# A change to a kernel

A Trainium2 kernel in raw Bass. Each change is traced through the code before it is run; then its result is given, and at the end why.

## The inputs

From the reference program:

~~~python
kernel_name = 'mk_cond_resid_d1_seqx_r2_26c2ff'
_drawn_inputs = setup_inputs
def setup_inputs(seed: int=0):
    np.random.seed(seed)
    _w = jnp.asarray
    def _rec_inputs():
        import jax
        import jax.numpy as jnp
        _rk = jax.random.key(seed)
        x = -0.000125 + 0.9999 * jax.random.normal(jax.random.fold_in(_rk, 1), (32, 512, 512), jnp.float32)
        _lenS = 512 - jax.random.randint(jax.random.fold_in(_rk, 7), (32,), 0, max(1, 512 // 4) + 1, jnp.int32)
        _lenS2 = 512 - jax.random.randint(jax.random.fold_in(_rk, 8), (32,), 0, max(1, 512 // 4) + 1, jnp.int32)
        cond_1024 = -0.00493535 + 1.00056 * jax.random.normal(jax.random.fold_in(_rk, 11), (32, 512), jnp.float32)
        return (x, cond_1024)
    x, cond_1024 = _rec_inputs()
    def _L0_cond_setup():
        import jax, jax.numpy as jnp
        import numpy as np
        import math
        N, T, D, H = (64, 256, 512, 512)
        def lstm_forward(x, h0, Wx, Wh, b):
            Hd = h0.shape[1]
            xW = jnp.einsum('ntd,dg->ntg', x, Wx) + b
            c0 = jnp.zeros_like(h0)
            def step(carry, xw_t):
                prev_h, prev_c = carry
                a = xw_t + prev_h @ Wh
                i = jax.nn.sigmoid(a[:, :Hd])
                f = jax.nn.sigmoid(a[:, Hd:2 * Hd])
                o = jax.nn.sigmoid(a[:, 2 * Hd:3 * Hd])
                g = jnp.tanh(a[:, 3 * Hd:])
                next_c = f * prev_c + i * g
                next_h = o * jnp.tanh(next_c)
                return ((next_h, next_c), next_h)
            (_, _), hs = jax.lax.scan(step, (h0, c0), jnp.swapaxes(xW, 0, 1))
            return jnp.swapaxes(hs, 0, 1)
        key = jax.random.key(seed)
        k1, k2, k3, k4 = jax.random.split(key, 4)
        x = jax.random.normal(k1, (N, T, D), dtype=jnp.float32)
        h0 = jax.random.normal(k2, (N, H), dtype=jnp.float32)
        Wx = jax.random.normal(k3, (D, 4 * H), dtype=jnp.float32) / math.sqrt(D)
        Wh = jax.random.normal(k4, (H, 4 * H), dtype=jnp.float32) / math.sqrt(H)
        b = jnp.zeros((4 * H,), dtype=jnp.float32)
        return {'x': x, 'h0': h0, 'Wx': Wx, 'Wh': Wh, 'b': b}
    _L0_cond_all = _L0_cond_setup()
    _L0_cond_in = {k: v for k, v in _L0_cond_all.items() if k in ('Wx', 'Wh', 'b')}
    del _L0_cond_all
    return {'x': x, 'cond_1024': cond_1024, 'L0_cond_Wx': _L0_cond_in['Wx'], 'L0_cond_Wh': _L0_cond_in['Wh'], 'L0_cond_b': _L0_cond_in['b']}
def setup_inputs(seed=0):
    import zlib
    import numpy as np
    out = dict(_drawn_inputs(seed))
    spreads = {'L0_cond_b': (0.0, 0.1)}
    factors = {}
    for name, (base, spread) in spreads.items():
        noise = np.random.default_rng([zlib.crc32(name.encode()), seed]).standard_normal(out[name].shape)
        drawn = base * np.exp(spread * noise) if base else spread * noise
        out[name] = jnp.asarray(drawn.astype(out[name].dtype))
    for name, factor in factors.items():
        out[name] = (out[name] * factor).astype(out[name].dtype)
    return out
~~~

## The kernel

This version passes the check below. Parts that the changes do not touch are left out, as marked.

~~~python
from contextlib import ExitStack
import numpy as np
import concourse.bass as bass
from concourse import mybir
F32 = mybir.dt.float32
F32R = mybir.dt.float32r
F16 = mybir.dt.float16
I32 = mybir.dt.int32
ALU = mybir.AluOpType
ACT = mybir.ActivationFunctionType
AX = mybir.AxisListType
def lstm_residual(nc, x, h0, Wx, Wh, bias, out):
    B, T, D = x.shape
    H = h0.shape[1]
    G = 4 * H
    P = 128
    NJ = H // P
    C = P
    NCH = D // P
    L = 32
    ZW = 4 * C
    HW = ZW // 2
    TB = P // B
    NB = T // TB
    NQ = T // 2
    BODY = 2
    NF = 7
    MANT = 23
    EXP_ONE = 127
    TOP_X = 12
    TOP_H = 14
    H_TOP = 12
    LOW_FIELD = EXP_ONE - 30
    ctx = ExitStack()
    with ctx:
        def sb(name, shape, dt=F32):
            return ctx.enter_context(nc.sbuf_tensor(name, shape, dt))
        def bank(name):
            return ctx.enter_context(nc.psum_tensor(name, [P, 512], F32))
        def sem(name):
            return ctx.enter_context(nc.semaphore(name))
        wx_hi = sb("wx_hi", [P, NF, 2, NJ * HW], F16)
        wx_lo = sb("wx_lo", [P, NF, 2, NJ * HW], F16)
        wh_hi = sb("wh_hi", [P, NCH, G], F16)
        wh_lo = sb("wh_lo", [P, NCH, G], F16)
        wx_raw = sb("wx_raw", [P, NCH, G])
        wh_raw = sb("wh_raw", [P, NCH, G])
        t1 = sb("t1", [P, 2, G // 2])
        t3 = sb("t3", [P, 2, G // 2])
        bias_bc = sb("bias_bc", [P, ZW])
        bias_d = sb("bias_d", [P, HW])
        x_in = sb("x_in", [P, 2, TB, C])
        x_abs = sb("x_abs", [P, TB * C], F16)
        x_T = sb("x_T", [P, NCH, TB, B])
        forms = sb("forms", [P, 2, 16, 2 * B])
# ... lines 56 to 59 left out
        x_res = sb("x_res", [P, 2, TB, C])
        y = sb("y", [P, 2, TB, C])
        h0_in = sb("h0_in", [P, C])
        h0_T = sb("h0_T", [P, NCH, B])
        act = sb("act", [P, ZW])
        gc = sb("gc", [P, 2, 2, C // 2])
        igfc = sb("igfc", [P, 2, 2, C // 2])
# ... lines 67 to 69 left out
        h_lo = sb("h_lo", [P, C], F16)
        hT_hi = sb("hT_hi", [P, NCH, B], F16)
        hT_lo = sb("hT_lo", [P, NCH, B], F16)
        wmax4 = sb("wmax4", [P, 2, NCH])
        wmax = sb("wmax", [P, 2])
        wmax_all = sb("wmax_all", [P, 2])
        wfield = sb("wfield", [P, 2], I32)
        wfield_c = sb("wfield_c", [P, 2], I32)
        w_scale = sb("w_scale", [P, 2], I32)
        zs_of_x = sb("zs_of_x", [P, 1])
        zs_of_h = sb("zs_of_h", [P, 1])
        scale_mul = sb("scale_mul", [P, 4], I32)
        scale_add = sb("scale_add", [P, 4], I32)
        xmax = sb("xmax", [P, 1])
        xmax_all = sb("xmax_all", [P, 2])
        xfield = sb("xfield", [P, 1], I32)
        xfield_n = sb("xfield_n", [P, 1], I32)
        zs = sb("zs", [P, 1], I32)
        scales = sb("scales", [P, 2, 4], I32)
        h_scale = sb("h_scale", [P, 1])
        Z = [bank(f"Z{s}") for s in range(TB)]
        run = [bank(f"run{e}") for e in range(2)]
        extra = [bank(f"extra{e}") for e in range(2)]
        wx_loaded = [sem(f"wx_loaded{ch}") for ch in range(NCH)]
        wh_loaded = [sem(f"wh_loaded{ch}") for ch in range(NCH)]
        bias_loaded = sem("bias_loaded")
        h0_loaded = sem("h0_loaded")
        x_loaded = [sem("x_loaded0"), sem("x_loaded1")]
        res_loaded = [sem("res_loaded0"), sem("res_loaded1")]
        y_stored = [sem("y_stored0"), sem("y_stored1")]
        t1_made = sem("t1_made")
        t2_made = sem("t2_made")
        t3_made = sem("t3_made")
        t4_made = sem("t4_made")
        wx_hi_cut = sem("wx_hi_cut")
        wx_lo_cut = sem("wx_lo_cut")
        wh_hi_cut = sem("wh_hi_cut")
        wh_lo_cut = sem("wh_lo_cut")
        wmax4_done = sem("wmax4_done")
        wh_summed = sem("wh_summed")
        wmax_done = sem("wmax_done")
        wmax_shared = sem("wmax_shared")
        wfield_done = sem("wfield_done")
        wfield_c_done = sem("wfield_c_done")
        w_scale_done = sem("w_scale_done")
        tables_done = sem("tables_done")
        h0_turned = sem("h0_turned")
        zeros_set = sem("zeros_set")
        c_cleared = sem("c_cleared")
        bias_d_done = sem("bias_d_done")
# ... lines 120 to 127 left out
        h_scale_set = sem("h_scale_set")
        z_unscale_set = sem("z_unscale_set")
        x_turned = sem("x_turned")
        x_scaled = sem("x_scaled")
# ... lines 132 to 139 left out
        raw_done = sem("raw_done")
# ... lines 141 to 154 left out
        z_done = sem("z_done")
# ... lines 156 to 164 left out
        x_view = x.rearrange("b t (j c) -> j b t c", j=NJ)
        out_view = out.rearrange("b t (j c) -> j b t c", j=NJ)
        wx_view = Wx.rearrange("(j ch l) g -> ch j l g", j=NJ, ch=NCH)
        wh_view = Wh.rearrange("(j ch l) g -> ch j l g", j=NJ, ch=NCH)
        bias_view = bias.rearrange("(g j c) -> j g c", g=4, j=NJ)
        h0_view = h0.rearrange("b (j c) -> j b c", j=NJ)
        HC = C // 2
        HG = G // 2
        W_ORDER = ((0, "B11"), (1, "B21"), (4, "T1"), (5, "T2"), (6, "T3"), (2, "B22"), (3, "T4"))
        W_PLACE = {k: place for place, (k, _) in enumerate(W_ORDER)}
        def half(tile, a):
            return tile[:, a * HC:(a + 1) * HC]
        def half_gates(tile, a):
            return tile.rearrange("p (g a c) -> p a g c", g=4, a=2)[:, a]
        def by_tile(w):
            return w.rearrange("p (g j c) -> p j g c", g=4, j=NJ)
        def half_by_tile(w):
            return w.rearrange("p (g j c) -> p j g c", g=2, j=NJ)
        def w_block(k, n):
            return wx_raw[:, 2 * k:2 * k + 2, n * HG:(n + 1) * HG]
        w_form = (w_block(0, 0), w_block(1, 0), w_block(1, 1), w_block(1, 0), t1, w_block(0, 1), t3)
        x_form = ((0, 0), (1, 0), (3, 1), (1, 1), (2, 0), (2, 1), (3, 0))
        def form(r, f, odd):
            return forms[:, r, 4 * f:4 * f + 4, odd * B:(odd + 1) * B]
        def forms_of_pair(r, e):
            return forms[:, r].rearrange("p (k e) s -> p e k s", e=2)[:, e]
        def x_scale(r):
            return scales[:, r, 0:1].bitcast(F32)
        def z_scale(r):
            return scales[:, r, 2:3].bitcast(F32)
        FIRST_PAIR = TB // 2
        def nth(q):
            return q - (FIRST_PAIR - 1)
        def taken(q):
            return (not isinstance(q, int) or q >= FIRST_PAIR) and within(q, NQ)
        def load_weights(engine, raw, view, loaded, tiles):
            for ch in range(NCH):
                for j in tiles:
                    engine.dma_start(raw[L * j:L * j + L, ch], view[ch, j]).then_inc(loaded[ch], 16)
        TURNS = (0, 2, 1, 3)
        def started(value):
            return not isinstance(value, int) or value > 0
        def first(n):
            return isinstance(n, int) and n == 0
        def within(value, end):
            return not isinstance(value, int) or value < end
# ... lines 211 to 222 left out
        def _(sp):
            def load_x(n, r):
                for j in range(NJ):
                    sp.dma_start(x_in[L * j:L * j + B, r], x_view[j, :, bass.ds(n * TB, TB), :]).then_inc(x_loaded[r], 16)
            def load_res(n, r):
                for j in range(NJ):
                    sp.dma_start(x_res[L * j:L * j + B, r], x_view[j, :, bass.ds(n * TB, TB), :]).then_inc(res_loaded[r], 16)
            load_x(0, 0)
            for j in range(NJ):
                sp.dma_start(bias_bc[L * j:L * j + B].rearrange("p (g c) -> p g c", g=4),
                             bias_view[j].partition_broadcast(B)).then_inc(bias_loaded, 16)
            load_weights(sp, wx_raw, wx_view, wx_loaded, TURNS)
            for j in range(NJ):
                sp.dma_start(h0_in[L * j:L * j + B], h0_view[j]).then_inc(h0_loaded, 16)
            load_x(1, 1)
            load_weights(sp, wh_raw, wh_view, wh_loaded, TURNS)
            load_res(0, 0)
            for n in range(3):
                sp.wait_ge(x_turned, n + 1)
# ... lines 242 to 267 left out
        def _(pe):
            def add(out, lhsT, rhs, last=False):
                return nc.tensor.matmul(out, lhsT, rhs, start=False, stop=last, skip_group_check=True)
# ... lines 271 to 275 left out
                mm.then_inc(banks_opened, 1)
            pe.wait_ge(bias_placed, TB)
            pe.wait_ge(x_turned, 1)
            for ch in range(NCH):
                pe.wait_ge(wx_loaded[ch], 16 * NJ)
                raw = by_tile(wx_raw[:, ch])
                for s in range(TB):
                    for j in range(NJ):
                        mm = add(Z[s][L * j:L * j + B, :], x0_T[:, ch, s, :], raw[:, j])
                mm.then_inc(raw_done, 1)
            pe.wait_ge(h0_turned, 1)
            for ch in range(NCH):
                pe.wait_ge(wh_loaded[ch], 16 * NJ)
                raw = by_tile(wh_raw[:, ch])
                for j in range(NJ):
                    mm = add(Z[0][L * j:L * j + B, :], h0_T[:, ch, :], raw[:, j], ch == NCH - 1)
            mm.then_inc(z_done, 1)
            def product(k, q, e, b, col, chunks=(0, 1)):
                f, odd = x_form[k]
                if isinstance(q, int) and q == FIRST_PAIR:
                    pe.wait_ge(wx_lo_cut, 2 * W_PLACE[k] + 2)
                for cp in chunks:
                    for xp, wp in ((x_hi, wx_hi), (x_hi, wx_lo), (x_lo, wx_hi)):
                        for j in range(NJ):
                            mm = add(b[L * j:L * j + B, col * HW:(col + 1) * HW], xp[:, e, 2 * f + cp, odd * B:(odd + 1) * B],
                                     half_by_tile(wp[:, k, cp])[:, j])
                return mm
# ... lines 303 to 363 left out
        def _(sc):
            def sum_of_x(n, r, count):
                sc.wait_ge(x_loaded[r], 16 * NJ * count)
                if started(n):
                    sc.wait_ge(xmax_shared, n)
                nc.scalar.activation(x_abs[:, :], x_in[:, r].rearrange("p t c -> p (t c)"), ACT.Abs,
                                     accum_out=xmax[:, :]).then_inc(xmax_done, 1)
            def scale_x(n, r):
                sc.wait_ge(x_turned, n + 1)
                sc.wait_ge(scales_done, n + 1)
                if started(n - 2):
                    sc.wait_ge(x_lo_cut, nth(2 * n - 3))
                nc.scalar.activation(forms[:, r, 0:8].rearrange("p k s -> p (k s)"),
                                     x_T[:, :, :, :].rearrange("p ch t b -> p (ch t b)"), ACT.Copy,
                                     scale=x_scale(r)).then_inc(x_scaled, 1)
            def cut_x_hi(q, n, r, e):
                sc.wait_ge(s4_done, n)
                if started(nth(q - 2)):
                    sc.wait_ge(slot_done, nth(q - 2))
                nc.scalar.activation(x_hi[:, e], forms_of_pair(r, e), ACT.Copy).then_inc(x_hi_cut, 1)
# ... lines 384 to 406 left out
            def set_z_unscale(n, r):
                sc.wait_ge(scales_done, n + 1)
                sc.sem_inc(scales_seen, 1)
                sc.reg_load(z_unscale, scales[0:1, r, 3:4]).then_inc(z_unscale_set, 1)
            def gates(t, s):
                scale = 1.0 if isinstance(t, int) and t == 0 else z_unscale
                for a in range(2):
                    nc.scalar.activation(half_gates(act, a)[:, 0:2], half_gates(Z[s], a)[:, 0:2],
                                         ACT.Sigmoid, scale=scale).then_inc(gates_done, 1)
                    nc.scalar.activation(gc[:, a, 0], half_gates(Z[s], a)[:, 3],
                                         ACT.Tanh, scale=scale).then_inc(gates_done, 1)
                nc.scalar.activation(act[:, 2 * C:3 * C], Z[s][:, 2 * C:3 * C],
                                     ACT.Sigmoid, scale=scale).then_inc(gates_done, 1)
            def tanh_of_c(t):
                for a in range(2):
                    sc.wait_ge(c_done, 2 * t + 1 + a)
                    nc.scalar.activation(half(tanh_c, a), gc[:, a, 1], ACT.Tanh).then_inc(gates_done, 1)
            sc.wait_ge(c_cleared, 1)
            nc.scalar.activation(tanh_c[:, 0:1], gc[:, 0, 1, 0:1], ACT.Sigmoid)
            sc.wait_ge(bias_loaded, 16 * NJ)
            sc.wait_ge(banks_opened, 8)
            for s in range(TB):
                nc.scalar.activation(Z[s][:, :], bias_bc[:, :], ACT.Copy).then_inc(bias_placed, 1)
            sum_of_x(0, 0, 1)
            sc.wait_ge(w_scale_done, 1)
            def cut_wx_hi(place):
                k, name = W_ORDER[place]
                made = {"T1": t1_made, "T2": t2_made, "T3": t3_made, "T4": t4_made}.get(name)
                for cp in range(2):
                    if made is not None:
                        sc.wait_ge(made, cp + 1)
                    nc.scalar.activation(wx_hi[:, k, cp], w_form[k][:, cp], ACT.Copy,
                                         scale=w_scale[:, 0:1].bitcast(F32)).then_inc(wx_hi_cut, 1)
            def cut_wh_hi(ch):
                nc.scalar.activation(wh_hi[:, ch], wh_raw[:, ch], ACT.Copy,
                                     scale=w_scale[:, 1:2].bitcast(F32)).then_inc(wh_hi_cut, 1)
            def sum_of_wh(ch):
                sc.wait_ge(wh_loaded[ch], 16 * NJ)
                nc.scalar.activation(wh_lo[:, ch], wh_raw[:, ch], ACT.Abs, accum_out=wmax4[:, 1, ch:ch + 1]).then_inc(wh_summed, 1)
            def scale_raw(s):
                sc.wait_ge(raw_done, NCH)
                sc.wait_ge(scales_done, 1)
                nc.scalar.activation(Z[s][:, :], Z[s][:, :], ACT.Copy, scale=z_scale(0)).then_inc(z_scaled, 1)
            for ch in range(NCH):
                cut_wx_hi(ch)
                if ch == 1:
                    sum_of_x(1, 1, 1)
                sum_of_wh(ch)
            cut_wx_hi(4)
            sc.wait_ge(w_scale_done, 2)
            cut_wh_hi(0)
            scale_x(1, 1)
            scale_raw(1)
            cut_wh_hi(1)
            cut_x_hi(2, 1, 1, 0)
            set_run(2, 0, 1)
            set_extra(2, 0, 1)
            sc.wait_ge(z_done, 1)
            gates(0, 0)
            cut_wh_hi(2)
            tanh_of_c(0)
            cut_wh_hi(3)
            scale_raw(2)
            scale_raw(3)
            set_z_unscale(0, 0)
            sum_of_x(2, 0, 2)
            cut_wx_hi(5)
            cut_wx_hi(6)
            def block(i, n, r):
                for s in range(TB):
                    if not first(n) or s > 0:
# ... lines 478 to 521 left out
        def _(v):
            def turn_x(n, r, count):
                v.wait_ge(x_loaded[r], 16 * NJ * count)
                if started(n - 1):
                    v.wait_ge(x_scaled, n - 1)
                x_turn = x0_T if isinstance(n, int) and n == 0 else x_T
                nc.vector.transpose(x_turn[:, :, :, :].rearrange("p ch t b -> p t ch b"),
                                    x_in[:, r].rearrange("p t (ch l) -> p t ch l", ch=NCH)).then_inc(x_turned, 1)
            def first_forms(n, r):
                v.wait_ge(x_scaled, n)
                if isinstance(n, int) and n == 1:
                    v.wait_ge(raw_done, NCH)
                nc.vector.tensor_tensor(form(r, 2, 0), form(r, 0, 1), form(r, 1, 1), ALU.add).then_inc(s1_done, 1)
                nc.vector.tensor_tensor(form(r, 3, 0), form(r, 0, 0), form(r, 0, 1), ALU.subtract).then_inc(s3_done, 1)
# ... lines 536 to 568 left out
            def scale_block(n, r):
                field_of_sum(n, r)
                negate_field(n)
                scale_of_z(n)
                scales_of_block(n, r)
            def set_h_scale(n, r):
                v.wait_ge(scales_done, n + 1)
                nc.vector.tensor_copy(h_scale[:, :], scales[:, r, 1:2].bitcast(F32)).then_inc(h_scale_set, 1)
                v.wait_ge(h_scale_set, n + 1)
            def largest_wx(ch):
                v.wait_ge(wx_loaded[ch], 16 * NJ)
                nc.vector.tensor_reduce(wmax4[:, 0, ch:ch + 1], wx_raw[:, ch], AX.X, ALU.max,
                                        apply_absolute_value=True).then_inc(wmax4_done, 1)
            def largest_weight(k):
                v.wait_ge((wmax4_done, wh_summed)[k], NCH)
                nc.vector.tensor_reduce(wmax[:, k:k + 1], wmax4[:, k], AX.X, ALU.max).then_inc(wmax_done, 1)
            def weight_scale(k):
                top = (TOP_X, TOP_H)[k]
                v.wait_ge(wmax_shared, k + 1)
                nc.vector.tensor_scalar(wfield[:, k:k + 1], wmax_all[:, k:k + 1].bitcast(I32), 255 << MANT, None,
                                        ALU.bitwise_and).then_inc(wfield_done, 1)
                v.wait_ge(wfield_done, k + 1)
                nc.vector.tensor_scalar(wfield_c[:, k:k + 1], wfield[:, k:k + 1], float(LOW_FIELD << MANT), None,
                                        ALU.max).then_inc(wfield_c_done, 1)
                v.wait_ge(wfield_c_done, k + 1)
                nc.vector.tensor_scalar(w_scale[:, k:k + 1], wfield_c[:, k:k + 1], -1.0,
                                        float((2 * EXP_ONE + top) << MANT), ALU.mult, ALU.add).then_inc(w_scale_done, 1)
            def make_t1(cp):
                v.wait_ge(wx_loaded[cp], 16 * NJ)
                nc.vector.tensor_tensor(t1[:, cp], w_block(0, 1)[:, cp], w_block(0, 0)[:, cp], ALU.subtract).then_inc(t1_made, 1)
            def make_t3(cp):
                v.wait_ge(wx_loaded[2 + cp], 16 * NJ)
                nc.vector.tensor_tensor(t3[:, cp], w_block(1, 1)[:, cp], w_block(0, 1)[:, cp], ALU.subtract).then_inc(t3_made, 1)
            def make_t2(cp):
                v.wait_ge(raw_done, cp + 1)
                v.wait_ge(t1_made, cp + 1)
                v.wait_ge(t3_made, cp + 1)
                nc.vector.tensor_tensor(w_block(0, 1)[:, cp], t3[:, cp], w_block(0, 0)[:, cp], ALU.add).then_inc(t2_made, 1)
            def make_t4(cp):
                v.wait_ge(raw_done, 2 + cp + 1)
                v.wait_ge(t2_made, cp + 1)
                v.wait_ge(wx_lo_cut, 2 * W_PLACE[1] + cp + 1)
                nc.vector.tensor_tensor(w_block(1, 0)[:, cp], w_block(1, 0)[:, cp], w_block(0, 1)[:, cp],
                                        ALU.subtract).then_inc(t4_made, 1)
            def cut_wx_lo(place):
                k, _ = W_ORDER[place]
                for cp in range(2):
                    v.wait_ge(wx_hi_cut, 2 * place + cp + 1)
                    nc.vector.scalar_tensor_tensor(wx_lo[:, k, cp], w_form[k][:, cp], w_scale[:, 0:1].bitcast(F32),
                                                   wx_hi[:, k, cp], ALU.mult, ALU.subtract).then_inc(wx_lo_cut, 1)
            def cut_wh_lo(ch):
                v.wait_ge(wh_hi_cut, ch + 1)
                nc.vector.scalar_tensor_tensor(wh_lo[:, ch], wh_raw[:, ch], w_scale[:, 1:2].bitcast(F32),
                                               wh_hi[:, ch], ALU.mult, ALU.subtract).then_inc(wh_lo_cut, 1)
            def constant_tables():
                nc.vector.memset(scale_mul[:, 0:3], 1).then_inc(tables_done, 1)
                nc.vector.memset(scale_mul[:, 3:4], -1).then_inc(tables_done, 1)
                nc.vector.memset(scale_add[:, 2:3], 0).then_inc(tables_done, 1)
                nc.vector.memset(scale_add[:, 3:4], (2 * EXP_ONE) << MANT).then_inc(tables_done, 1)
            def scale_tables():
                v.wait_ge(w_scale_done, 2)
                nc.vector.tensor_scalar(zs_of_x[:, :], w_scale[:, 0:1], float((EXP_ONE + TOP_X) << MANT), None,
                                        ALU.add).then_inc(tables_done, 1)
                nc.vector.tensor_scalar(zs_of_h[:, :], w_scale[:, 1:2], float(H_TOP << MANT), None,
                                        ALU.add).then_inc(tables_done, 1)
                nc.vector.tensor_scalar(scale_add[:, 0:2], w_scale[:, :], -1.0, float(EXP_ONE << MANT),
                                        ALU.mult, ALU.add).then_inc(tables_done, 1)
                v.wait_ge(tables_done, 7)
            def prepare():
                nc.vector.memset(hT_hi[:, 0, :], 0.0).then_inc(zeros_set, 1)
                nc.vector.memset(x_lo[:, 0], 0.0).then_inc(zeros_set, 1)
                nc.vector.memset(gc[:, :, 1], 0.0).then_inc(c_cleared, 1)
                constant_tables()
                turn_x(0, 0, 1)
                v.wait_ge(bias_loaded, 16 * NJ)
                nc.vector.tensor_tensor(bias_d[:, :], bias_bc[:, HW:], bias_bc[:, 0:HW], ALU.subtract).then_inc(bias_d_done, 1)
                for ch in range(NCH):
                    largest_wx(ch)
                    if ch < 2:
                        make_t1(ch)
                    if ch == 2:
                        make_t3(0)
                largest_weight(0)
                make_t3(1)
                v.wait_ge(h0_loaded, 16 * NJ)
                nc.vector.transpose(h0_T[:, :, :], h0_in[:, :].rearrange("p (ch l) -> p ch l", ch=NCH)).then_inc(h0_turned, 1)
                weight_scale(0)
                make_t2(0)
                cut_wx_lo(0)
                make_t2(1)
                turn_x(1, 1, 1)
                cut_wx_lo(1)
                cut_wx_lo(2)
                cut_wx_lo(3)
                largest_weight(1)
                make_t4(0)
                make_t4(1)
                weight_scale(1)
                scale_tables()
                scale_block(0, 0)
                scale_block(1, 1)
                set_h_scale(0, 0)
                cut_wx_lo(4)
                cut_wh_lo(0)
                first_forms(1, 1)
                last_forms(1, 1)
                cut_wh_lo(1)
                cut_x_lo(2, 1, 0)
            def high_part_of_h(t, a):
                v.wait_ge(gates_done, 7 * t + 6 + a)
                nc.vector.scalar_tensor_tensor(half(h_hi, a), half_gates(act, a)[:, 2], h_scale[:, :], half(tanh_c, a),
                                               ALU.mult, ALU.mult).then_inc(h_hi_done, 1)
            def turn_high_part(t, a):
                v.wait_ge(h_hi_done, 2 * t + 1 + a)
                nc.vector.transpose(hT_hi[:, NCH // 2 * a:NCH // 2 * (a + 1), :],
                                    half(h_hi, a).rearrange("p (ch l) -> p ch l", l=L)).then_inc(hT_hi_done, 1)
# ... lines 685 to 695 left out
            def last_c(t):
                v.wait_ge(igfc_done, 3 * t + 3)
                nc.vector.tensor_tensor(gc[:, 1, 1], igfc[:, 1, 1], igfc[:, 1, 0], ALU.add).then_inc(c_done, 1)
            def step(t):
# ... lines 700 to 706 left out
                    nc.vector.tensor_tensor(h32[:, :], act[:, 2 * C:3 * C], tanh_c[:, :], ALU.mult).then_inc(h32_done, 1)
                    v.wait_ge(h32_done, t + 1)
                    return
                if started(t):
                    high_part_of_h(t, 0)
                    last_c(t)
                else:
                    last_c(t)
                    cut_wh_lo(2)
                    high_part_of_h(t, 0)
                turn_high_part(t, 0)
                high_part_of_h(t, 1)
                turn_high_part(t, 1)
# ... lines 720 to 732 left out
                nc.vector.tensor_tensor(y[:, r, s], h32[:, :], x_res[:, r, s], ALU.add).then_inc(y_done, 1)
            def block(i, n, r):
                for s in range(TB):
                    step(n * TB + s)
                    if first(n) and s == 0:
                        cut_wh_lo(3)
                        turn_x(2, 0, 2)
                        scale_block(2, 0)
                    if first(n) and s == 1:
                        cut_wx_lo(5)
                    if first(n) and s == 2:
                        cut_wx_lo(6)
                    if s == 3 and within(n + 3, NB):
                        field_of_sum(n + 3, 1 - r)
                    add_x(i, s, r)
# ... lines 748 to 794 left out
            def block(i, n, r):
                if within(n + 3, NB):
                    share_xmax(n + 3, 1 - r)
            run_blocks(pool, block)
def kernel(x, cond_1024, L0_cond_Wx, L0_cond_Wh, L0_cond_b):
# ... lines 800 to 804 left out
    ins = [nc.dram_tensor(name, a.shape, mybir.dt.from_np(a.dtype), kind="ExternalInput").ap()
           for name, a in arrays.items()]
    y = nc.dram_tensor("out_y", arrays["in_x"].shape, F32, kind="ExternalOutput").ap()
# ... lines 808 to 810 left out
~~~

## The check

Each version is built for the chip and then run in the instruction-level simulator with its race detector on. The run must end, and the outputs must be finite and agree with the reference within bounds. A version can fail by a data race, a semaphore race, a deadlock, NaN or inf, wrong values, a read of memory that it has not written, or a refusal by the build. The simulator fills memory that was never written with NaN and refuses most reads of bytes that still belong to an earlier tile.

## Change 1, to the kernel above

~~~diff
--- before.py
+++ after.py
@@ -28,6 +28,7 @@
     MANT = 23
     EXP_ONE = 127
     TOP_X = 12
+    TOP_W = 13
     TOP_H = 14
     H_TOP = 12
     LOW_FIELD = EXP_ONE - 30
@@ -60,7 +61,7 @@
         x_res = sb("x_res", [P, 2, TB, C])
         y = sb("y", [P, 2, TB, C])
         h0_in = sb("h0_in", [P, C])
-        h0_T = sb("h0_T", [P, NCH, B])
+        h_T = sb("h_T", [P, NCH, B])
         act = sb("act", [P, ZW])
         gc = sb("gc", [P, 2, 2, C // 2])
         igfc = sb("igfc", [P, 2, 2, C // 2])
@@ -70,22 +71,24 @@
         h_lo = sb("h_lo", [P, C], F16)
         hT_hi = sb("hT_hi", [P, NCH, B], F16)
         hT_lo = sb("hT_lo", [P, NCH, B], F16)
-        wmax4 = sb("wmax4", [P, 2, NCH])
+        wsum = sb("wsum", [P, 2, NCH])
         wmax = sb("wmax", [P, 2])
         wmax_all = sb("wmax_all", [P, 2])
+        row_max = sb("row_max", [P, 2])
+        row_field = sb("row_field", [P, 2], I32)
         wfield = sb("wfield", [P, 2], I32)
         wfield_c = sb("wfield_c", [P, 2], I32)
-        w_scale = sb("w_scale", [P, 2], I32)
+        w_scale = sb("w_scale", [P, 4], I32)
         zs_of_x = sb("zs_of_x", [P, 1])
         zs_of_h = sb("zs_of_h", [P, 1])
-        scale_mul = sb("scale_mul", [P, 4], I32)
-        scale_add = sb("scale_add", [P, 4], I32)
+        scale_mul = sb("scale_mul", [P, 5], I32)
+        scale_add = sb("scale_add", [P, 5], I32)
         xmax = sb("xmax", [P, 1])
         xmax_all = sb("xmax_all", [P, 2])
         xfield = sb("xfield", [P, 1], I32)
         xfield_n = sb("xfield_n", [P, 1], I32)
         zs = sb("zs", [P, 1], I32)
-        scales = sb("scales", [P, 2, 4], I32)
+        scales = sb("scales", [P, 2, 5], I32)
         h_scale = sb("h_scale", [P, 1])
         Z = [bank(f"Z{s}") for s in range(TB)]
         run = [bank(f"run{e}") for e in range(2)]
@@ -105,15 +108,18 @@
         wx_lo_cut = sem("wx_lo_cut")
         wh_hi_cut = sem("wh_hi_cut")
         wh_lo_cut = sem("wh_lo_cut")
-        wmax4_done = sem("wmax4_done")
+        wx_summed = sem("wx_summed")
         wh_summed = sem("wh_summed")
+        row_max_done = sem("row_max_done")
+        row_field_done = sem("row_field_done")
+        row_scale_done = sem("row_scale_done")
         wmax_done = sem("wmax_done")
         wmax_shared = sem("wmax_shared")
         wfield_done = sem("wfield_done")
         wfield_c_done = sem("wfield_c_done")
         w_scale_done = sem("w_scale_done")
         tables_done = sem("tables_done")
-        h0_turned = sem("h0_turned")
+        h_turned = sem("h_turned")
         zeros_set = sem("zeros_set")
         c_cleared = sem("c_cleared")
         bias_d_done = sem("bias_d_done")
@@ -171,7 +177,10 @@
         HC = C // 2
         HG = G // 2
         W_ORDER = ((0, "B11"), (1, "B21"), (4, "T1"), (5, "T2"), (6, "T3"), (2, "B22"), (3, "T4"))
-        W_PLACE = {k: place for place, (k, _) in enumerate(W_ORDER)}
+        W_NAMED = {name: k for k, name in W_ORDER}
+        CUT = {(k, cp): cp * NF + place for cp in range(2) for place, (k, _) in enumerate(W_ORDER)}
+        WX_ARRIVE = (0, 2, 1, 3)
+        WX_NTH = {ch: n + 1 for n, ch in enumerate(WX_ARRIVE)}
         def half(tile, a):
             return tile[:, a * HC:(a + 1) * HC]
         def half_gates(tile, a):
@@ -188,17 +197,21 @@
             return forms[:, r, 4 * f:4 * f + 4, odd * B:(odd + 1) * B]
         def forms_of_pair(r, e):
             return forms[:, r].rearrange("p (k e) s -> p e k s", e=2)[:, e]
-        def x_scale(r):
-            return scales[:, r, 0:1].bitcast(F32)
+        def x_scale(r, cp):
+            return scales[:, r, cp:cp + 1].bitcast(F32)
         def z_scale(r):
-            return scales[:, r, 2:3].bitcast(F32)
+            return scales[:, r, 3:4].bitcast(F32)
+        def row_scale(cp):
+            return w_scale[:, cp:cp + 1].bitcast(F32)
+        def wh_scale():
+            return w_scale[:, 2:3].bitcast(F32)
         FIRST_PAIR = TB // 2
         def nth(q):
             return q - (FIRST_PAIR - 1)
         def taken(q):
             return (not isinstance(q, int) or q >= FIRST_PAIR) and within(q, NQ)
-        def load_weights(engine, raw, view, loaded, tiles):
-            for ch in range(NCH):
+        def load_weights(engine, raw, view, loaded, chunks, tiles):
+            for ch in chunks:
                 for j in tiles:
                     engine.dma_start(raw[L * j:L * j + L, ch], view[ch, j]).then_inc(loaded[ch], 16)
         TURNS = (0, 2, 1, 3)
@@ -227,15 +240,11 @@
             def load_res(n, r):
                 for j in range(NJ):
                     sp.dma_start(x_res[L * j:L * j + B, r], x_view[j, :, bass.ds(n * TB, TB), :]).then_inc(res_loaded[r], 16)
-            load_x(0, 0)
-            for j in range(NJ):
-                sp.dma_start(bias_bc[L * j:L * j + B].rearrange("p (g c) -> p g c", g=4),
-                             bias_view[j].partition_broadcast(B)).then_inc(bias_loaded, 16)
-            load_weights(sp, wx_raw, wx_view, wx_loaded, TURNS)
+            load_weights(sp, wx_raw, wx_view, wx_loaded, WX_ARRIVE, TURNS)
             for j in range(NJ):
                 sp.dma_start(h0_in[L * j:L * j + B], h0_view[j]).then_inc(h0_loaded, 16)
             load_x(1, 1)
-            load_weights(sp, wh_raw, wh_view, wh_loaded, TURNS)
+            load_weights(sp, wh_raw, wh_view, wh_loaded, range(NCH), TURNS)
             load_res(0, 0)
             for n in range(3):
                 sp.wait_ge(x_turned, n + 1)
@@ -276,25 +285,25 @@
                 mm.then_inc(banks_opened, 1)
             pe.wait_ge(bias_placed, TB)
             pe.wait_ge(x_turned, 1)
-            for ch in range(NCH):
+            for ch in WX_ARRIVE:
                 pe.wait_ge(wx_loaded[ch], 16 * NJ)
                 raw = by_tile(wx_raw[:, ch])
                 for s in range(TB):
                     for j in range(NJ):
                         mm = add(Z[s][L * j:L * j + B, :], x0_T[:, ch, s, :], raw[:, j])
                 mm.then_inc(raw_done, 1)
-            pe.wait_ge(h0_turned, 1)
+            pe.wait_ge(h_turned, 1)
             for ch in range(NCH):
                 pe.wait_ge(wh_loaded[ch], 16 * NJ)
                 raw = by_tile(wh_raw[:, ch])
                 for j in range(NJ):
-                    mm = add(Z[0][L * j:L * j + B, :], h0_T[:, ch, :], raw[:, j], ch == NCH - 1)
+                    mm = add(Z[0][L * j:L * j + B, :], h_T[:, ch, :], raw[:, j], ch == NCH - 1)
             mm.then_inc(z_done, 1)
             def product(k, q, e, b, col, chunks=(0, 1)):
                 f, odd = x_form[k]
-                if isinstance(q, int) and q == FIRST_PAIR:
-                    pe.wait_ge(wx_lo_cut, 2 * W_PLACE[k] + 2)
                 for cp in chunks:
+                    if isinstance(q, int) and q == FIRST_PAIR:
+                        pe.wait_ge(wx_lo_cut, CUT[k, cp] + 1)
                     for xp, wp in ((x_hi, wx_hi), (x_hi, wx_lo), (x_lo, wx_hi)):
                         for j in range(NJ):
                             mm = add(b[L * j:L * j + B, col * HW:(col + 1) * HW], xp[:, e, 2 * f + cp, odd * B:(odd + 1) * B],
@@ -373,9 +382,10 @@
                 sc.wait_ge(scales_done, n + 1)
                 if started(n - 2):
                     sc.wait_ge(x_lo_cut, nth(2 * n - 3))
-                nc.scalar.activation(forms[:, r, 0:8].rearrange("p k s -> p (k s)"),
-                                     x_T[:, :, :, :].rearrange("p ch t b -> p (ch t b)"), ACT.Copy,
-                                     scale=x_scale(r)).then_inc(x_scaled, 1)
+                for cp in range(2):
+                    nc.scalar.activation(forms[:, r, 0:8].rearrange("p (f cp e) s -> p cp f (e s)", f=2, cp=2)[:, cp],
+                                         x_T[:, :, :, :].rearrange("p (f cp) t b -> p cp f (t b)", cp=2)[:, cp], ACT.Copy,
+                                         scale=x_scale(r, cp)).then_inc(x_scaled, 1)
             def cut_x_hi(q, n, r, e):
                 sc.wait_ge(s4_done, n)
                 if started(nth(q - 2)):
@@ -407,7 +417,7 @@
             def set_z_unscale(n, r):
                 sc.wait_ge(scales_done, n + 1)
                 sc.sem_inc(scales_seen, 1)
-                sc.reg_load(z_unscale, scales[0:1, r, 3:4]).then_inc(z_unscale_set, 1)
+                sc.reg_load(z_unscale, scales[0:1, r, 4:5]).then_inc(z_unscale_set, 1)
             def gates(t, s):
                 scale = 1.0 if isinstance(t, int) and t == 0 else z_unscale
                 for a in range(2):
@@ -421,6 +431,11 @@
                 for a in range(2):
                     sc.wait_ge(c_done, 2 * t + 1 + a)
                     nc.scalar.activation(half(tanh_c, a), gc[:, a, 1], ACT.Tanh).then_inc(gates_done, 1)
+            for j in range(NJ):
+                sc.dma_start(x_in[L * j:L * j + B, 0], x_view[j, :, 0:TB, :]).then_inc(x_loaded[0], 16)
+            for j in range(NJ):
+                sc.dma_start(bias_bc[L * j:L * j + B].rearrange("p (g c) -> p g c", g=4),
+                             bias_view[j].partition_broadcast(B)).then_inc(bias_loaded, 16)
             sc.wait_ge(c_cleared, 1)
             nc.scalar.activation(tanh_c[:, 0:1], gc[:, 0, 1, 0:1], ACT.Sigmoid)
             sc.wait_ge(bias_loaded, 16 * NJ)
@@ -428,50 +443,60 @@
             for s in range(TB):
                 nc.scalar.activation(Z[s][:, :], bias_bc[:, :], ACT.Copy).then_inc(bias_placed, 1)
             sum_of_x(0, 0, 1)
-            sc.wait_ge(w_scale_done, 1)
-            def cut_wx_hi(place):
-                k, name = W_ORDER[place]
-                made = {"T1": t1_made, "T2": t2_made, "T3": t3_made, "T4": t4_made}.get(name)
-                for cp in range(2):
+            def cut_wx_hi(cp, *forms_cut):
+                for name in forms_cut:
+                    k = W_NAMED[name]
+                    made = {"T1": t1_made, "T2": t2_made, "T3": t3_made, "T4": t4_made}.get(name)
                     if made is not None:
                         sc.wait_ge(made, cp + 1)
-                    nc.scalar.activation(wx_hi[:, k, cp], w_form[k][:, cp], ACT.Copy,
-                                         scale=w_scale[:, 0:1].bitcast(F32)).then_inc(wx_hi_cut, 1)
+                    nc.scalar.activation(wx_hi[:, k, cp], w_form[k][:, cp], ACT.Copy, scale=row_scale(cp)).then_inc(wx_hi_cut, 1)
             def cut_wh_hi(ch):
-                nc.scalar.activation(wh_hi[:, ch], wh_raw[:, ch], ACT.Copy,
-                                     scale=w_scale[:, 1:2].bitcast(F32)).then_inc(wh_hi_cut, 1)
+                nc.scalar.activation(wh_hi[:, ch], wh_raw[:, ch], ACT.Copy, scale=wh_scale()).then_inc(wh_hi_cut, 1)
+            def sum_of_wx(ch):
+                sc.wait_ge(wx_loaded[ch], 16 * NJ)
+                nc.scalar.activation(wh_hi[:, ch], wx_raw[:, ch], ACT.Abs, accum_out=wsum[:, 0, ch:ch + 1]).then_inc(wx_summed, 1)
             def sum_of_wh(ch):
                 sc.wait_ge(wh_loaded[ch], 16 * NJ)
-                nc.scalar.activation(wh_lo[:, ch], wh_raw[:, ch], ACT.Abs, accum_out=wmax4[:, 1, ch:ch + 1]).then_inc(wh_summed, 1)
+                nc.scalar.activation(wh_lo[:, ch], wh_raw[:, ch], ACT.Abs, accum_out=wsum[:, 1, ch:ch + 1]).then_inc(wh_summed, 1)
             def scale_raw(s):
                 sc.wait_ge(raw_done, NCH)
                 sc.wait_ge(scales_done, 1)
                 nc.scalar.activation(Z[s][:, :], Z[s][:, :], ACT.Copy, scale=z_scale(0)).then_inc(z_scaled, 1)
-            for ch in range(NCH):
-                cut_wx_hi(ch)
-                if ch == 1:
-                    sum_of_x(1, 1, 1)
-                sum_of_wh(ch)
-            cut_wx_hi(4)
+            sum_of_wx(0)
+            sum_of_wx(2)
+            sc.wait_ge(row_scale_done, 1)
+            cut_wx_hi(0, "B11", "B21", "T1")
+            sum_of_wx(1)
+            cut_wx_hi(0, "T2", "T3")
+            sum_of_wx(3)
+            cut_wx_hi(0, "B22", "T4")
+            sc.wait_ge(row_scale_done, 2)
+            cut_wx_hi(1, "B11", "B21")
+            sum_of_wh(0)
+            sum_of_x(1, 1, 1)
+            cut_wx_hi(1, "T1", "T2")
+            sum_of_wh(1)
+            cut_wx_hi(1, "T3", "B22")
+            sum_of_wh(2)
+            cut_wx_hi(1, "T4")
+            sum_of_wh(3)
+            sc.wait_ge(z_done, 1)
+            gates(0, 0)
+            tanh_of_c(0)
             sc.wait_ge(w_scale_done, 2)
             cut_wh_hi(0)
             scale_x(1, 1)
             scale_raw(1)
             cut_wh_hi(1)
             cut_x_hi(2, 1, 1, 0)
+            cut_wh_hi(2)
             set_run(2, 0, 1)
             set_extra(2, 0, 1)
-            sc.wait_ge(z_done, 1)
-            gates(0, 0)
-            cut_wh_hi(2)
-            tanh_of_c(0)
             cut_wh_hi(3)
             scale_raw(2)
             scale_raw(3)
             set_z_unscale(0, 0)
             sum_of_x(2, 0, 2)
-            cut_wx_hi(5)
-            cut_wx_hi(6)
             def block(i, n, r):
                 for s in range(TB):
                     if not first(n) or s > 0:
@@ -523,12 +548,12 @@
             def turn_x(n, r, count):
                 v.wait_ge(x_loaded[r], 16 * NJ * count)
                 if started(n - 1):
-                    v.wait_ge(x_scaled, n - 1)
+                    v.wait_ge(x_scaled, 2 * (n - 1))
                 x_turn = x0_T if isinstance(n, int) and n == 0 else x_T
                 nc.vector.transpose(x_turn[:, :, :, :].rearrange("p ch t b -> p t ch b"),
                                     x_in[:, r].rearrange("p t (ch l) -> p t ch l", ch=NCH)).then_inc(x_turned, 1)
             def first_forms(n, r):
-                v.wait_ge(x_scaled, n)
+                v.wait_ge(x_scaled, 2 * n)
                 if isinstance(n, int) and n == 1:
                     v.wait_ge(raw_done, NCH)
                 nc.vector.tensor_tensor(form(r, 2, 0), form(r, 0, 1), form(r, 1, 1), ALU.add).then_inc(s1_done, 1)
@@ -573,17 +598,23 @@
                 scales_of_block(n, r)
             def set_h_scale(n, r):
                 v.wait_ge(scales_done, n + 1)
-                nc.vector.tensor_copy(h_scale[:, :], scales[:, r, 1:2].bitcast(F32)).then_inc(h_scale_set, 1)
+                nc.vector.tensor_copy(h_scale[:, :], scales[:, r, 2:3].bitcast(F32)).then_inc(h_scale_set, 1)
                 v.wait_ge(h_scale_set, n + 1)
-            def largest_wx(ch):
-                v.wait_ge(wx_loaded[ch], 16 * NJ)
-                nc.vector.tensor_reduce(wmax4[:, 0, ch:ch + 1], wx_raw[:, ch], AX.X, ALU.max,
-                                        apply_absolute_value=True).then_inc(wmax4_done, 1)
+            def scale_of_rows(cp):
+                v.wait_ge(wx_summed, 2 * cp + 2)
+                nc.vector.scalar_tensor_tensor(row_max[:, cp:cp + 1], wsum[:, 0, cp:cp + 1], 2.0 ** (LOW_FIELD - EXP_ONE),
+                                               wsum[:, 0, 2 + cp:3 + cp], ALU.max, ALU.max).then_inc(row_max_done, 1)
+                v.wait_ge(row_max_done, cp + 1)
+                nc.vector.tensor_scalar(row_field[:, cp:cp + 1], row_max[:, cp:cp + 1].bitcast(I32), 255 << MANT, None,
+                                        ALU.bitwise_and).then_inc(row_field_done, 1)
+                v.wait_ge(row_field_done, cp + 1)
+                nc.vector.tensor_scalar(w_scale[:, cp:cp + 1], row_field[:, cp:cp + 1], -1.0,
+                                        float((2 * EXP_ONE + TOP_W) << MANT), ALU.mult, ALU.add).then_inc(row_scale_done, 1)
             def largest_weight(k):
-                v.wait_ge((wmax4_done, wh_summed)[k], NCH)
-                nc.vector.tensor_reduce(wmax[:, k:k + 1], wmax4[:, k], AX.X, ALU.max).then_inc(wmax_done, 1)
+                v.wait_ge((wx_summed, wh_summed)[k], NCH)
+                nc.vector.tensor_reduce(wmax[:, k:k + 1], wsum[:, k], AX.X, ALU.max).then_inc(wmax_done, 1)
             def weight_scale(k):
-                top = (TOP_X, TOP_H)[k]
+                top, at = ((TOP_W, 3), (TOP_H, 2))[k]
                 v.wait_ge(wmax_shared, k + 1)
                 nc.vector.tensor_scalar(wfield[:, k:k + 1], wmax_all[:, k:k + 1].bitcast(I32), 255 << MANT, None,
                                         ALU.bitwise_and).then_inc(wfield_done, 1)
@@ -591,7 +622,7 @@
                 nc.vector.tensor_scalar(wfield_c[:, k:k + 1], wfield[:, k:k + 1], float(LOW_FIELD << MANT), None,
                                         ALU.max).then_inc(wfield_c_done, 1)
                 v.wait_ge(wfield_c_done, k + 1)
-                nc.vector.tensor_scalar(w_scale[:, k:k + 1], wfield_c[:, k:k + 1], -1.0,
+                nc.vector.tensor_scalar(w_scale[:, at:at + 1], wfield_c[:, k:k + 1], -1.0,
                                         float((2 * EXP_ONE + top) << MANT), ALU.mult, ALU.add).then_inc(w_scale_done, 1)
             def make_t1(cp):
                 v.wait_ge(wx_loaded[cp], 16 * NJ)
@@ -600,38 +631,39 @@
                 v.wait_ge(wx_loaded[2 + cp], 16 * NJ)
                 nc.vector.tensor_tensor(t3[:, cp], w_block(1, 1)[:, cp], w_block(0, 1)[:, cp], ALU.subtract).then_inc(t3_made, 1)
             def make_t2(cp):
-                v.wait_ge(raw_done, cp + 1)
+                v.wait_ge(raw_done, WX_NTH[cp])
+                v.wait_ge(wx_summed, WX_NTH[cp])
                 v.wait_ge(t1_made, cp + 1)
                 v.wait_ge(t3_made, cp + 1)
                 nc.vector.tensor_tensor(w_block(0, 1)[:, cp], t3[:, cp], w_block(0, 0)[:, cp], ALU.add).then_inc(t2_made, 1)
             def make_t4(cp):
-                v.wait_ge(raw_done, 2 + cp + 1)
+                v.wait_ge(raw_done, WX_NTH[2 + cp])
                 v.wait_ge(t2_made, cp + 1)
-                v.wait_ge(wx_lo_cut, 2 * W_PLACE[1] + cp + 1)
+                v.wait_ge(wx_lo_cut, CUT[1, cp] + 1)
                 nc.vector.tensor_tensor(w_block(1, 0)[:, cp], w_block(1, 0)[:, cp], w_block(0, 1)[:, cp],
                                         ALU.subtract).then_inc(t4_made, 1)
-            def cut_wx_lo(place):
-                k, _ = W_ORDER[place]
-                for cp in range(2):
-                    v.wait_ge(wx_hi_cut, 2 * place + cp + 1)
-                    nc.vector.scalar_tensor_tensor(wx_lo[:, k, cp], w_form[k][:, cp], w_scale[:, 0:1].bitcast(F32),
-                                                   wx_hi[:, k, cp], ALU.mult, ALU.subtract).then_inc(wx_lo_cut, 1)
+            def cut_wx_lo(cp, *forms_cut):
+                for name in forms_cut:
+                    k = W_NAMED[name]
+                    v.wait_ge(wx_hi_cut, CUT[k, cp] + 1)
+                    nc.vector.scalar_tensor_tensor(wx_lo[:, k, cp], w_form[k][:, cp], row_scale(cp), wx_hi[:, k, cp],
+                                                   ALU.mult, ALU.subtract).then_inc(wx_lo_cut, 1)
             def cut_wh_lo(ch):
                 v.wait_ge(wh_hi_cut, ch + 1)
-                nc.vector.scalar_tensor_tensor(wh_lo[:, ch], wh_raw[:, ch], w_scale[:, 1:2].bitcast(F32),
-                                               wh_hi[:, ch], ALU.mult, ALU.subtract).then_inc(wh_lo_cut, 1)
+                nc.vector.scalar_tensor_tensor(wh_lo[:, ch], wh_raw[:, ch], wh_scale(), wh_hi[:, ch],
+                                               ALU.mult, ALU.subtract).then_inc(wh_lo_cut, 1)
             def constant_tables():
-                nc.vector.memset(scale_mul[:, 0:3], 1).then_inc(tables_done, 1)
-                nc.vector.memset(scale_mul[:, 3:4], -1).then_inc(tables_done, 1)
-                nc.vector.memset(scale_add[:, 2:3], 0).then_inc(tables_done, 1)
-                nc.vector.memset(scale_add[:, 3:4], (2 * EXP_ONE) << MANT).then_inc(tables_done, 1)
+                nc.vector.memset(scale_mul[:, 0:4], 1).then_inc(tables_done, 1)
+                nc.vector.memset(scale_mul[:, 4:5], -1).then_inc(tables_done, 1)
+                nc.vector.memset(scale_add[:, 3:4], 0).then_inc(tables_done, 1)
+                nc.vector.memset(scale_add[:, 4:5], (2 * EXP_ONE) << MANT).then_inc(tables_done, 1)
             def scale_tables():
                 v.wait_ge(w_scale_done, 2)
-                nc.vector.tensor_scalar(zs_of_x[:, :], w_scale[:, 0:1], float((EXP_ONE + TOP_X) << MANT), None,
+                nc.vector.tensor_scalar(zs_of_x[:, :], w_scale[:, 3:4], float((EXP_ONE + TOP_X) << MANT), None,
                                         ALU.add).then_inc(tables_done, 1)
-                nc.vector.tensor_scalar(zs_of_h[:, :], w_scale[:, 1:2], float(H_TOP << MANT), None,
+                nc.vector.tensor_scalar(zs_of_h[:, :], w_scale[:, 2:3], float(H_TOP << MANT), None,
                                         ALU.add).then_inc(tables_done, 1)
-                nc.vector.tensor_scalar(scale_add[:, 0:2], w_scale[:, :], -1.0, float(EXP_ONE << MANT),
+                nc.vector.tensor_scalar(scale_add[:, 0:3], w_scale[:, 0:3], -1.0, float(EXP_ONE << MANT),
                                         ALU.mult, ALU.add).then_inc(tables_done, 1)
                 v.wait_ge(tables_done, 7)
             def prepare():
@@ -642,38 +674,40 @@
                 turn_x(0, 0, 1)
                 v.wait_ge(bias_loaded, 16 * NJ)
                 nc.vector.tensor_tensor(bias_d[:, :], bias_bc[:, HW:], bias_bc[:, 0:HW], ALU.subtract).then_inc(bias_d_done, 1)
-                for ch in range(NCH):
-                    largest_wx(ch)
-                    if ch < 2:
-                        make_t1(ch)
-                    if ch == 2:
-                        make_t3(0)
+                make_t1(0)
+                make_t3(0)
+                scale_of_rows(0)
+                make_t2(0)
+                cut_wx_lo(0, "B11", "B21")
+                make_t4(0)
+                make_t1(1)
+                cut_wx_lo(0, "T1", "T2", "T3")
+                make_t3(1)
+                scale_of_rows(1)
                 largest_weight(0)
-                make_t3(1)
+                make_t2(1)
+                cut_wx_lo(0, "B22", "T4")
+                cut_wx_lo(1, "B11", "B21")
+                make_t4(1)
                 v.wait_ge(h0_loaded, 16 * NJ)
-                nc.vector.transpose(h0_T[:, :, :], h0_in[:, :].rearrange("p (ch l) -> p ch l", ch=NCH)).then_inc(h0_turned, 1)
+                nc.vector.transpose(h_T[:, :, :], h0_in[:, :].rearrange("p (ch l) -> p ch l", ch=NCH)).then_inc(h_turned, 1)
                 weight_scale(0)
-                make_t2(0)
-                cut_wx_lo(0)
-                make_t2(1)
                 turn_x(1, 1, 1)
-                cut_wx_lo(1)
-                cut_wx_lo(2)
-                cut_wx_lo(3)
+                cut_wx_lo(1, "T1", "T2", "T3", "B22", "T4")
                 largest_weight(1)
-                make_t4(0)
-                make_t4(1)
+                step(0)
                 weight_scale(1)
                 scale_tables()
                 scale_block(0, 0)
                 scale_block(1, 1)
                 set_h_scale(0, 0)
-                cut_wx_lo(4)
                 cut_wh_lo(0)
                 first_forms(1, 1)
                 last_forms(1, 1)
                 cut_wh_lo(1)
                 cut_x_lo(2, 1, 0)
+                cut_wh_lo(2)
+                cut_wh_lo(3)
             def high_part_of_h(t, a):
                 v.wait_ge(gates_done, 7 * t + 6 + a)
                 nc.vector.scalar_tensor_tensor(half(h_hi, a), half_gates(act, a)[:, 2], h_scale[:, :], half(tanh_c, a),
@@ -707,13 +741,8 @@
                     nc.vector.tensor_tensor(h32[:, :], act[:, 2 * C:3 * C], tanh_c[:, :], ALU.mult).then_inc(h32_done, 1)
                     v.wait_ge(h32_done, t + 1)
                     return
-                if started(t):
-                    high_part_of_h(t, 0)
-                    last_c(t)
-                else:
-                    last_c(t)
-                    cut_wh_lo(2)
-                    high_part_of_h(t, 0)
+                high_part_of_h(t, 0)
+                last_c(t)
                 turn_high_part(t, 0)
                 high_part_of_h(t, 1)
                 turn_high_part(t, 1)
@@ -733,15 +762,11 @@
                 nc.vector.tensor_tensor(y[:, r, s], h32[:, :], x_res[:, r, s], ALU.add).then_inc(y_done, 1)
             def block(i, n, r):
                 for s in range(TB):
-                    step(n * TB + s)
+                    if not first(n) or s > 0:
+                        step(n * TB + s)
                     if first(n) and s == 0:
-                        cut_wh_lo(3)
                         turn_x(2, 0, 2)
                         scale_block(2, 0)
-                    if first(n) and s == 1:
-                        cut_wx_lo(5)
-                    if first(n) and s == 2:
-                        cut_wx_lo(6)
                     if s == 3 and within(n + 3, NB):
                         field_of_sum(n + 3, 1 - r)
                     add_x(i, s, r)
~~~

### Trace

1. Hunks in order.
- TOP_W = 13 is added. `h0_T` becomes `h_T` and `wmax4` becomes `wsum`. `row_max` and `row_field` are new. `w_scale` grows to 4 columns; `scale_mul`, `scale_add` and `scales` grow to 5.
- Semaphores: `wx_summed`, `row_max_done`, `row_field_done` and `row_scale_done` are new, and `h_turned` is a rename.
- `W_PLACE` becomes `W_NAMED`, `CUT`, `WX_ARRIVE` and `WX_NTH`. Scale accessors move by a column.
- The first x load and the bias load move from the SP queue to the ACT queue; Wx arrives in the order 0,2,1,3.
- PE: raw products follow that order, and `product` waits per `cp`.
- ScalarE: `scale_x` is split in two, `sum_of_wx` is added, and cuts go by row half. `gates(0, 0)` and `tanh_of_c(0)` move ahead of the wait for `w_scale_done` 2.
- VectorE: `x_scaled` waits double, `scale_of_rows` is added, cuts are regrouped, and `step(0)` moves into `prepare` together with `cut_wh_lo(2)` and `cut_wh_lo(3)`. The first block skips step 0.

2. Loads. Does x_loaded[0] still count right? ACT issues four DMAs of 16, giving 64, and both `turn_x(0, 0, 1)` and `sum_of_x(0, 0, 1)` wait for 64. The second load into slot 0 is still SP's and raises it to 128, after `sp.wait_ge(x_turned, n + 1)`. Its exact neighbours are left out. The bias gets 64, which matches `16 * NJ`. Each Wx chunk has its own semaphore, so arrival order cannot fill another chunk's count.

3. Raw products. WX_NTH = {0:1, 2:2, 1:3, 3:4}, and PE increments `raw_done` once per chunk in that same order. `make_t2(0)` waits raw_done 1 (chunk 0 read) and wx_summed 1; `make_t2(1)` waits 3 and 3. `make_t4(0)` overwrites chunk 2 after raw_done 2, and `make_t4(1)` overwrites chunk 3 after raw_done 4. The reads of chunks 2 and 3 by ScalarE's sums are covered: `scale_of_rows` waits wx_summed 2 and then 4, ahead of each. TensorE matmuls complete in program order, as the Trainium skill's TensorE page states, so counting by chunk is sound.

4. Cut order. CUT for cp 0 is B11 0, B21 1, T1 2, T2 3, T3 4, B22 5, T4 6; cp 1 adds 7. ScalarE's calls run B11, B21, T1, T2, T3, B22, T4 for each half, and VectorE's calls run in the same order. `make_t4(0)` waits wx_lo_cut 2, available after `cut_wx_lo(0, "B11", "B21")`; `make_t4(1)` waits 9, available after 7+2. These counts hold.

5. Is there a cycle between ScalarE and VectorE? ScalarE sums chunks 0 and 2, then waits row_scale_done 1. VectorE has issued make_t1(0) and make_t3(0), and scale_of_rows(0) then supplies it. ScalarE's cut of T2 needs t2_made 1, which VectorE makes right after. VectorE's lo cut of B21 needs hi count 2, which ScalarE has by then. The low cut of T3 needs hi count 5, before which ScalarE only sums chunk 1. scale_of_rows(1) needs wx_summed 4; ScalarE reaches sum_of_wx(3) with no wait on it. T4 of cp 0 needs t4_made 1, already issued. In cp 1, T2 needs t2_made 2 and T4 needs t4_made 2; VectorE issues both before its wait for h0. The Pool code that shares the maxima is left out, so its order is not judged.

6. Does the early `gates(0, 0)` starve? z_done follows the matmuls with h_T, which need h_turned 1 and the Wh loads. VectorE transposes h0 into `h_T` before `weight_scale(0)`, and PE reads it under that name. PE's wx_lo_cut waits come only later, in `product`. Then `largest_weight(1)` needs wh_summed 4, which ScalarE issues before its z_done wait. So step 0 is reached.

7. Scratch overlap. `sum_of_wx` writes wh_hi as throwaway output, and `cut_wh_hi` overwrites it later on the same engine, behind its wait for row_scale_done 2, which follows wx_summed 4. `sum_of_wh` writes wh_lo; `cut_wh_lo` waits wh_hi_cut, issued afterwards. The accumulator columns of wsum are distinct per chunk.

8. Scales. w_scale columns 0 and 1 come from scale_of_rows, 2 from k=1 and 3 from k=0. scale_add[:, 0:3] reads columns 0:3, and 3 and 4 are memset, so seven `tables_done` increments still match the wait for 7. Integer fields are multiples of 2^23, so fp32 arithmetic on them is exact. `scales_of_block` is left out, so whether it spans five columns is not shown.

9. `scale_x`. forms[:, r, 0:8] splits as f=2, cp=2, e=2 with 64 columns, giving [2,128] per half. x_T gives f=2 and t·b = 4·32 = 128. The shapes agree. Two increments per block match `2 * n` and `2 * (n - 1)`.

10. `step(0)` in `prepare`: what does it read? The printed tail is `high_part_of_h(t, 0)`, `last_c(t)`, `turn_high_part(t, 0)`, and so on. `high_part_of_h` waits `gates_done, 7 * t + 6 + a`, which is 6 and 7 for t=0, and then computes `half_gates(act, a)[:, 2]` times `h_scale[:, :]` times `half(tanh_c, a)`. Who writes h_scale? The only printed writer is `set_h_scale`, whose `tensor_copy(h_scale[:, :], scales[:, r, 2:3]...)` comes from `set_h_scale(0, 0)`. In the new `prepare` the order is `step(0)`, `weight_scale(1)`, `scale_tables()`, `scale_block(0, 0)`, `scale_block(1, 1)`, `set_h_scale(0, 0)`. The write is therefore behind the read on the same engine queue.

11. Could step(0) return before that read? Part of `step` is left out, and a `return` follows the h32 line. In the passing code, however, the `else` of `if started(t)` ran `cut_wh_lo(2)`. `started` is false only for an integer t not above 0, so that branch exists for t=0. wh_lo chunk 2 had no other printed producer before. The return therefore belongs to some other t, and t=0 reaches `high_part_of_h`. Before the change, `set_h_scale(0, 0)` in `prepare` preceded every step.

12. Could another engine fill h_scale? Its value depends on `scales`, which needs `scales_done`. The printed chain for that starts from `w_scale_done` 2, after `weight_scale(1)`, also behind step(0). No memset touches h_scale; `prepare` clears only hT_hi, x_lo and gc. The scalar operand [P, 1] is thus bytes that nothing wrote, which the simulator holds as NaN. The gates wait cannot help, since gates_done 6 needs only Z[0] and c.

13. Consequence. The read happens on every schedule, because VectorE is FIFO. NaN would next enter h_hi and hT_hi and the recurrence, but the read itself is the first event. The later write of h_scale behind the read is a secondary matter.

14. Weighing. Counts, cut order and early waits hold on the printed lines; the Pool order and `scales_of_block` remain unseen. The certain fault is the moved `step(0)`, which uses h_scale ahead of its only writer. The forecast is a read of never-written memory, with NaN along the way as the alternative name for the same fault.

Verdict before the run: it reads memory that it has not written, or goes out of bounds (chance of passing: 4 in 100).

### Result

The version read memory that it had not written, or went out of bounds.

~~~text
RuntimeError: Attempt to read data for sbuf tensor h_scale (id: 54) accessed memory that's uninitialized
~~~

## Trying a fix

Step 10 found it: the uninitialized `h_scale` of the message is the operand of `high_part_of_h` in the moved `step(0)`. The read must follow `set_h_scale(0, 0)`, which needs `weight_scale(1)`; moving the call behind it keeps the true scale and leaves `step(0)` in `prepare`.

~~~diff
--- before.py
+++ after.py
@@ -696,5 +696,4 @@
                 cut_wx_lo(1, "T1", "T2", "T3", "B22", "T4")
                 largest_weight(1)
-                step(0)
                 weight_scale(1)
                 scale_tables()
@@ -702,4 +701,5 @@
                 scale_block(1, 1)
                 set_h_scale(0, 0)
+                step(0)
                 cut_wh_lo(0)
                 first_forms(1, 1)
~~~

`set_h_scale(0, 0)` writes `h_scale` and waits for `h_scale_set` before `step(0)` reads it. ScalarE may stop in `tanh_of_c(0)`, but the scale chain needs only sums issued earlier: `wh_summed` 4 and both block sums of x. So no printed cycle arises, and semaphore counts stay. The left-out Pool order, `scales_of_block` with five columns and the rest of `step` could still hide a second fault; passing is more likely than not. Chance of passing: 80 in 100.

The patched version passed the check.

The run confirms that the patched order builds, ends and gives right values; it was not run on a chip. The patch cures the fault but adds more order than needed: `last_c(0)`, which does not read `h_scale`, now also follows the scale chain. No second place to mend shows. The forecast's "needs only sums issued earlier: `wh_summed` 4 and both block sums of x" is false: `zs_of_x` also needs `wx_summed` 4, through `weight_scale(0)`.

## Why change 1 failed

The deciding rule, write before read, comes from the message and the code's order. Before the change, `prepare` ran `set_h_scale(0, 0)` before `block` ran step 0, and its closing `v.wait_ge(h_scale_set, n + 1)` held that step until the write had finished. On a chip (not run) the kernel would likewise not have put the scale there before the read.

The trace in hindsight. The forecast was right, and by the true cause. Step 10 decided it; step 12 excluded another source.

Step 11 is false in "wh_lo chunk 2 had no other printed producer before": `sum_of_wh(2)` also writes `wh_lo[:, 2]`, as step 7 says. Step 12 is false in "`prepare` clears only hT_hi, x_lo and gc": it also calls `constant_tables()`, which sets column 3 of `scale_add` to 0. Neither moves the verdict.

Steps 2, 5, 8 and 11 lean on left-out lines. The result settles that step 0 reaches the read; NaN in the recurrence (step 13) is not run. The later write named there precedes the read in the patched version.

To carry over. When a step is moved earlier on an in-order engine queue, list every operand it reads, scalar operands included, and check that the write of the value it needs, on whichever engine, is still ordered to finish ahead of it; a wait on another engine's counter covers only the writes that count follows.
